# A change to a kernel

A Trainium2 kernel in raw Bass. Each change is traced through the code before it is run; then its result is given, and at the end why.

## The inputs

From the reference program:

~~~python
kernel_name = 'mk_cond_resid_d2_seqx_r4_488e15'
~~~

The reference program's inputs, by name, type and shape:

~~~text
x: float32 [4, 512, 256]
cond_1024: float32 [4, 256]
L0_cond_base_up: float32 [256, 256]
L0_cond_base_down: float32 [256, 256]
L0_cond_ln_gamma: float32 [256]
L0_cond_ln_beta: float32 [256]
L0_cond_W1: float32 [256, 256]
L0_cond_bias1: float32 [256]
L0_cond_W2: float32 [256, 8192]
L0_cond_bias2: float32 [8192]
L1_cond_Wx: float32 [256, 256]
L1_cond_Wh: float32 [256, 256]
L1_cond_b: float32 [256]
~~~

## The kernel

This version passes the check below. Parts that the changes do not touch are left out, as marked.

~~~python
from contextlib import ExitStack
import concourse.bass as bass
from concourse import mybir
F32 = mybir.dt.float32
BF16 = mybir.dt.bfloat16
ALU = mybir.AluOpType
ACT = mybir.ActivationFunctionType
AX = mybir.AxisListType
P = 128
RANK = 8
LN_EPS = 1e-5
TS = 16
PAIR = 2 * TS
NPART = 3
def adaptive_lowrank_then_recurrence(nc, x, cond, base_up, base_down, ln_gamma, ln_beta, W1, bias1, W2,
                                     bias2, Wx, Wh, b_rnn, out):
    B, T, D = x.shape
    K2 = D // P
    NTYPE = 4
    A1, B1, A2, B2 = range(NTYPE)
    Q = B * RANK
    WCOL = D * RANK
    CH = 512
    NCH = WCOL // CH
    HC = CH // 2
    NTT = T // P
    NTILE = T // TS
    NPAIR = NTILE // 2
    RING = 2 * PAIR
    TC = TS * B
    DH = HC // RANK
    W = 52
    BL = PAIR
    NBL = T // BL
    T0 = 2 * BL
    WARM = 16
    LAST = 8
    assert B * PAIR == P
    assert Q == 32 and K2 == 2 and D == 256 and T == 512 and NCH == 4
    with ExitStack() as ctx:
        def sb(name, shape, dt=F32):
            return ctx.enter_context(nc.sbuf_tensor(name, shape, dt))
        def sem(name):
            return ctx.enter_context(nc.semaphore(name))
        bank = [ctx.enter_context(nc.psum_tensor(f"bank{i}", [P, 512], F32)) for i in range(8)]
# ... lines 46 to 65 left out
        qsel = sb("qsel", [P, Q])
# ... lines 67 to 80 left out
        b1T = sb("b1T", [P, K2, NCH, Q])
# ... lines 82 to 86 left out
        v0_sb = sb("v0_sb", [P, B, BL])
        mid0 = sb("mid0", [P, K2, B, T0])
# ... lines 89 to 145 left out
        turn_ready = sem("turn_ready")
        b2d_ready = sem("b2d_ready")
        a1d_ready = sem("a1d_ready")
        a2T_psum = sem("a2T_psum")
        a2T_ready = sem("a2T_ready")
        b1T_psum = sem("b1T_psum")
        b1T_ready = sem("b1T_ready")
        u_psum = sem("u_psum")
        u_ready = sem("u_ready")
        v0_psum = sem("v0_psum")
        v0_ready = sem("v0_ready")
# ... lines 157 to 166 left out
        fmid_ready = sem("fmid_ready")
        fv_psum = sem("fv_psum")
        fv_ready = sem("fv_ready")
        fup_psum = sem("fup_psum")
# ... lines 171 to 183 left out
        l_ready = sem("l_ready")
        z_ready = sem("z_ready")
        y_ready = sem("y_ready")
        yT_ready = sem("yT_ready")
        o_ready = sem("o_ready")
        x2_packed = sem("x2_packed")
        packed = sem("packed")
        last_psum = sem("last_psum")
        last_ready = sem("last_ready")
        out_done = sem("out_done")
        block = ctx.enter_context(nc.Block())
        PLACE = {A2: 0, B2: 2, B1: 0, A1: 2}
        def wbank(j, c):
            return bank[PLACE[j] + c][:, 0:HC]
        def last_bank(h):
            return (wbank(A1, 1)[:, 0:P], bank[7][:, P:2 * P])[h]
        def turned(c):
            return bank[7 - c][:, P:2 * P].rearrange("p (e q) -> p e q", q=Q)
        def spread_out(j):
            return {A2: a1d, B1: b2d, A1: a1d, B2: b2d}[j]
        def hpre(m):
            return (bank[7], bank[3])[m][:, D + B * m:D + B * (m + 1)]
        def slot(pair, s):
            return (PAIR * pair + s) % RING
        def state_before(pair, s, k):
            return h_start[:, k] if pair == 0 and s == 0 else h_ring[:, k, slot(pair, s - 1)]
        def state_hi_before(pair, s, k):
            return h_start_hi[:, k] if pair == 0 and s == 0 else h_hi[:, k, slot(pair, s - 1)]
        SUMS, TURN, ROWS = 3, 4, 5
        FILL, TURN_ROWS = 10, 12
        U, DOWN, DOWN_U, V, UP, UP_V = range(6)
        DOWN_STEPS = {0: (U, 0, 0), 1: (U, 0, 1), 2: (DOWN, 0, 0), 3: (DOWN, 0, 1), 4: (DOWN, 1, 0), 5: (DOWN, 1, 1),
                      6: (DOWN_U, 0, 0), 7: (DOWN_U, 1, 0)}
        UP_STEPS = {0: (V, 0, 0), 1: (V, 0, 1), 2: (UP, 0, 0), 3: (UP, 0, 1), 6: (UP, 1, 0), 7: (UP, 1, 1),
                    8: (UP_V, 0, 0), 9: (UP_V, 1, 0)}
        FIRST_UP_STEPS = {i: what for i, what in UP_STEPS.items() if i >= 2}
        INPUTS = (11, 11, 0, 11, 10, 9)
        NUNIT = B * (NTT - 1)
        def block_of(tile):
            blk = (tile + 3) // 2 if tile % 2 else tile // 2 + 1
            return blk if blk < NBL else None
        def product_of(tile, i):
            if block_of(tile) is None:
                return None
            return (DOWN_STEPS if tile % 2 else UP_STEPS if tile else FIRST_UP_STEPS).get(i)
        def unit_of(u):
            return 1 + u // B, u % B
        def zbank(p, q, m):
            return bank[4 * p + 2 * q + m]
        def free_bank(tile, r):
            return bank[4 * (1 - tile % 2) + r]
        def fill_out(tile, r):
            return free_bank(tile, 1 + r)[:, P:2 * P]
        def rows_out(tile):
            return free_bank(tile, 3)[:, 2 * P:4 * P]
        def more_rows_out(h):
            return free_bank(0, h)[:, 2 * P:4 * P]
        EARLY = PAIR - LAST
        EARLY_SUMS, X2_LAST, EARLY_TURN, EARLY_ROWS = TS - LAST + 1, 3, 11, 12
        def early_rows():
            return bank[0][:, D:2 * D]
        def last_rows(k):
            return bank[1 + k][0:B * LAST, 0:P]
        def over_pairs(body):
            for pair in range(NPAIR):
                body(pair, pair == 0, pair == NPAIR - 1)
# ... lines 250 to 252 left out
            def load_x(n):
                sp.dma_start(x_sb[:, :, n], x[:, P * n:P * (n + 1)].rearrange("b p d -> p b d")).then_inc(ld_x[n], 16)
            def load_w2(j):
                for c in range(2):
                    for k in range(K2):
                        sp.dma_start(w2_sb[:, k, j, 2 * CH * c:2 * CH * (c + 1)],
                                     w2v[k, :, j, 2 * CH * c:2 * CH * (c + 1)]).then_inc(ld_w2[j][c][k], 16)
# ... lines 260 to 273 left out
            def write_pair(done_pair):
                sp.wait_ge(o_ready, done_pair + 1)
                sp.dma_start(out[:, PAIR * done_pair:PAIR * (done_pair + 1), :], o_sb[:]).then_inc(out_done, 16)
            def output(pair, first, last):
                if not first:
                    write_pair(pair - 1)
                if last:
                    sp.wait_ge(o_ready, pair + 1)
                    for b in range(B):
                        sp.dma_start(out[b, PAIR * pair:PAIR * pair + EARLY, :], o_sb[PAIR * b:PAIR * b + EARLY]).then_inc(
                            out_done, 16)
                    sp.wait_ge(last_ready, K2)
                    sp.dma_start(out[:, PAIR * pair + EARLY:PAIR * (pair + 1), :], o_last[:]).then_inc(out_done, 16)
# ... lines 287 to 289 left out
        def _(pool):
# ... lines 291 to 302 left out
            rows = NTYPE * 2 * NCH
            nc.gpsimd.tensor_copy(quadrant[:], ident[0:rows, 0:rows].unsqueeze(2).broadcast_to([rows, rows, Q])).then_inc(
                quadrant_ready, 1)
            count = [2]
            def then_wait(ins):
                count[0] += 1
                ins.then_inc(pool_step, 1)
                pool.wait_ge(pool_step, count[0])
            def parts(src, dst):
                then_wait(nc.gpsimd.tensor_copy(dst[0][:], src[:]))
                then_wait(nc.gpsimd.tensor_tensor(wres[:, 0], src[:], dst[0][:], ALU.subtract))
                then_wait(nc.gpsimd.tensor_copy(dst[1][:], wres[:, 0]))
                then_wait(nc.gpsimd.tensor_tensor(wres[:, 1], wres[:, 0], dst[1][:], ALU.subtract))
                return nc.gpsimd.tensor_copy(dst[2][:], wres[:, 1])
            nc.gpsimd.memset(h_start[:, :, B:W], 0.0).then_inc(pad_ready, 1)
# ... lines 318 to 335 left out
        def _(act):
# ... lines 337 to 347 left out
            for m in range(K2):
                nc.scalar.copy(h_start[:, m, 0:B], bank[7][:, B * m:B * (m + 1)]).then_inc(h_ready, 1)
            for k in range(K2):
                act.wait_ge(tr_ready, k + 1)
                nc.scalar.copy(xT[:, k, :, 0:T0], bank[6 - k][:, 0:B * T0].rearrange("p (b t) -> p b t", b=B)).then_inc(
                    tr_moved, 1)
            for m in range(K2):
                act.wait_ge(hpre_ready, m + 1)
                nc.scalar.activation(gT[:, m, :], hpre(m), ACT.Gelu).then_inc(g_ready, 1)
            act.wait_ge(a2T_psum, 1)
            nc.scalar.copy(a2T[:, 0], turned(0)).then_inc(a2T_ready, 1)
            act.wait_ge(upT_psum, 1)
            nc.scalar.copy(upT[:].rearrange("p k n -> p (k n)"), bank[7][:]).then_inc(upT_ready, 1)
            for m in range(K2):
                act.wait_ge(mid_psum, m + 1)
                nc.scalar.activation(mid0[:, m].rearrange("p b t -> p (b t)"), bank[4 + m][:, 0:B * T0],
                                     ACT.Gelu).then_inc(mid_ready, 1)
            act.wait_ge(b1T_psum, 1)
            nc.scalar.copy(b1T[:, 0], turned(0)).then_inc(b1T_ready, 1)
            WX_PARTS = {0: (1, 0), 1: (1, 1), 7: (2, 0), 8: (2, 1)}
            def part_of_wx(i, k):
                if i == 0 and k == 0:
                    act.wait_ge(ld_wx, 16)
                if i > 0:
                    act.wait_ge(wx_rest, K2 * (i - 1) + k + 1)
                src = wx_sb[:, k] if i == 0 else wres[:, i - 1, k]
                nc.scalar.copy(wxp[i][:, k], src).then_inc(wx_part if i < 2 else wxp_ready, 1)
            for k in range(K2):
                part_of_wx(0, k)
            def x_part1(col0):
                nc.scalar.copy(xp[0][:], x2T[:, :, bass.ds(col0, TC)]).then_inc(xp1_ready, 1)
            def x_part2(tile_no):
                act.wait_ge(xr_ready, tile_no)
                nc.scalar.copy(xp[1][:], x_res[:]).then_inc(xp2_ready, 1)
            def move_rows(done_pair):
                act.wait_ge(yT_ready, K2 * (done_pair + 1))
                if not (isinstance(done_pair, int) and done_pair == 0):
                    act.wait_ge(out_done, 16 * done_pair)
                nc.scalar.copy(o_sb[:], zbank(1, 0, 0)[:, D:2 * D]).then_inc(o_ready, 1)
            def move_early_rows(done_pair):
                act.wait_ge(yT_ready, K2 * (done_pair + 1))
                act.wait_ge(out_done, 16 * done_pair)
                nc.scalar.copy(o_sb[:], early_rows()).then_inc(o_ready, 1)
            def fill_mid(tile, m):
                act.wait_ge(fmid_psum, K2 * (block_of(tile) - 2) + m + 1)
                nc.scalar.activation(mid[:, m].rearrange("p b t -> p (b t)"), fill_out(tile, 1 + m), ACT.Gelu).then_inc(
                    fmid_ready, 1)
            def fill_more_rows(h):
                act.wait_ge(rows_psum, h + 1)
                nc.scalar.copy(xT[:, :, :, T0:P].rearrange("p k b (q r) -> p r k b q", r=2)[:, h],
                               more_rows_out(h).rearrange("p (k b q) -> p k b q", k=K2, b=B)).then_inc(rows_moved, 1)
            def fill_rows(tile):
                n, b = unit_of(tile)
                act.wait_ge(rows_psum, tile + 3)
                nc.scalar.copy(xT[:, :, b, P * n:P * (n + 1)],
                               rows_out(tile).rearrange("p (k t) -> p k t", k=K2)).then_inc(rows_moved, 1)
# ... lines 404 to 439 left out
        def _(dve):
            steps = [0]
            def then_wait(ins):
                steps[0] += 1
                ins.then_inc(dve_step, 1)
                dve.wait_ge(dve_step, steps[0])
            dve.wait_ge(ld_cond, 16)
            then_wait(nc.vector.bn_stats(stats[:], cond_sb[:]))
            nc.vector.bn_aggr(mv[:], stats[:]).then_inc(var_ready, 1)
            dve.wait_ge(std_ready, 1)
            then_wait(nc.vector.reciprocal(rstd[:], std[:]))
            then_wait(nc.vector.tensor_scalar(cn[:], cond_sb[:], mv[:, 0:1], rstd[:], ALU.subtract, ALU.mult))
            dve.wait_ge(ld_gb, 32)
            then_wait(nc.vector.tensor_tensor(cn[:], cn[:], gamma_sb[:], ALU.mult))
            nc.vector.tensor_tensor(cn[:], cn[:], beta_sb[:], ALU.add).then_inc(cn_ready, 1)
            dve.wait_ge(const_ready, 4)
            nc.vector.tensor_reduce(rmask[:], sel3[:].rearrange("p q r -> p r q"), AX.X, ALU.add)
            nc.vector.tensor_reduce(qmask[:], ident[:].rearrange("p (e q) -> p e q", q=Q), AX.X, ALU.add)
            nc.vector.tensor_reduce(qsel[:], ident[:].rearrange("p (e q) -> p q e", q=Q), AX.X, ALU.add)
            then_wait(nc.vector.tensor_reduce(bmask[:], sel3[:].rearrange("p (j b) r -> p b j r", b=B), AX.XY,
                                              ALU.add))
            dve.wait_ge(cT_psum, 1)
            nc.vector.tensor_copy(cT[:].rearrange("p k b -> p (k b)"),
                                  bank[2][:, 0:K2 * B]).then_inc(cT_ready, 1)
            dve.wait_ge(g_ready, 2)
            nc.vector.tensor_copy(gRep[:], gT[:].unsqueeze(3).broadcast_to([P, K2, B, RANK])).then_inc(grep_ready, 1)
            def keep_rank(j, c):
                dve.wait_ge(w_ready[j], c + 1)
                tmp = wmul[:, c].rearrange("p (d r) -> p d r", r=RANK)
                then_wait(nc.vector.tensor_tensor(
                    tmp, wbank(j, c).rearrange("p (d r) -> p d r", r=RANK),
                    rmask[:].unsqueeze(1).broadcast_to([P, DH, RANK]), ALU.mult))
                nc.vector.tensor_reduce(fac[j][:, c], tmp, AX.X, ALU.add).then_inc(fac_ready[j], 1)
                dve.wait_ge(fac_ready[j], c + 1)
            def keep_last_rank():
                half = DH // 2
                for h in range(2):
                    dve.wait_ge(w_ready[A1], 2 + h)
                    steps[0] += 1
                    nc.vector.tensor_tensor(
                        wmul[:, 1].rearrange("p (d r) -> p d r", r=RANK)[:, half * h:half * (h + 1)],
                        last_bank(h).rearrange("p (d r) -> p d r", r=RANK),
                        rmask[:].unsqueeze(1).broadcast_to([P, half, RANK]), ALU.mult).then_inc(dve_step, 1)
                dve.wait_ge(dve_step, steps[0])
                nc.vector.tensor_reduce(fac[A1][:, 1], wmul[:, 1].rearrange("p (d r) -> p d r", r=RANK), AX.X,
                                        ALU.add).then_inc(fac_ready[A1], 1)
                dve.wait_ge(fac_ready[A1], 2)
            def spread(dst, j, c):
                return nc.vector.tensor_tensor(dst[:, P * c:P * (c + 1)].rearrange("p (e n) -> p e n", e=NCH),
                                               fac[j][:, c].unsqueeze(1).broadcast_to([P, NCH, DH]),
                                               qmask[:].unsqueeze(2).broadcast_to([P, NCH, DH]), ALU.mult)
            def make_x2(n, t0, t1):
                return nc.vector.scalar_tensor_tensor(
                    out=x2T[:, n].rearrange("p (t b) -> p b t", b=B)[:, :, t0:t1], in0=xT[:, n, :, t0:t1], scalar=2.0,
                    in1=bank[4 + n][:, 0:B * BL].rearrange("p (b t) -> p b t", b=B)[:, :, t0:t1], op0=ALU.mult, op1=ALU.add)
            def residue(pair, s):
                q = s % 2
                for k in range(K2):
                    dve.wait_ge(h_ready, 2 * PAIR * pair + 2 * s + k + 1)
                    nc.vector.tensor_tensor(r_ring[:, k, q, 0:B], state_before(pair, s, k)[:, 0:B],
                                            state_hi_before(pair, s, k)[:, 0:B], ALU.subtract).then_inc(r_ready, 1)
                for k in range(K2):
                    dve.wait_ge(r_ready, 2 * PAIR * pair + 2 * s + k + 1)
                    nc.vector.tensor_tensor(l_ring[:, k, q, 0:B], r_ring[:, k, q, 0:B], r_hi[:, k, q, 0:B],
                                            ALU.subtract).then_inc(l_ready, 1)
            for c in range(2):
                keep_rank(A2, c)
                spread(a1d, A2, c).then_inc(turn_ready, 1)
            dve.wait_ge(a2T_psum, 2)
            nc.vector.tensor_copy(a2T[:, 1], turned(1)).then_inc(a2T_ready, 1)
            for c in range(2):
                keep_rank(B2, c)
            dve.wait_ge(u_psum, 1)
            nc.vector.tensor_tensor(u0_sb[:], bank[6][:, 0:B * T0].rearrange("p (b t) -> p b t", b=B),
                                    bmask[:].unsqueeze(2).broadcast_to([P, B, T0]), ALU.mult).then_inc(u_ready, 1)
            residue(0, 0)
            for c in range(2):
                keep_rank(B1, c)
                spread(b2d, B1, c).then_inc(turn_ready, 1)
            dve.wait_ge(b1T_psum, 2)
            nc.vector.tensor_copy(b1T[:, 1], turned(1)).then_inc(b1T_ready, 1)
            keep_rank(A1, 0)
            dve.wait_ge(v0_psum, 1)
            nc.vector.tensor_tensor(v0_sb[:], bank[6][:, 0:B * BL].rearrange("p (b t) -> p b t", b=B),
                                    bmask[:].unsqueeze(2).broadcast_to([P, B, BL]), ALU.mult).then_inc(v0_ready, 1)
            spread(a1d, A1, 0).then_inc(a1d_ready, 1)
            dve.wait_ge(up_psum, 1)
            make_x2(0, 0, TS).then_inc(x2_first, 1)
            keep_last_rank()
            dve.wait_ge(up_psum, 2)
            make_x2(1, 0, TS).then_inc(x2_first, 1)
            make_x2(0, TS, BL).then_inc(x2_next, 1)
            def x_res1(tile_no, col0):
                dve.wait_ge(xp1_ready, tile_no)
                nc.vector.tensor_tensor(x_res[:], x2T[:, :, bass.ds(col0, TC)], xp[0][:],
                                        ALU.subtract).then_inc(xr_ready, 1)
            def x_part3(tile_no):
                dve.wait_ge(xp2_ready, tile_no)
                nc.vector.tensor_tensor(xp[2][:], x_res[:], xp[1][:], ALU.subtract).then_inc(xp3_ready, 1)
            def output_sum(p, col0, in_pair, steps=TS):
                if p == 0 and not (isinstance(in_pair, int) and in_pair == 0):
                    dve.wait_ge(yT_ready, K2 * in_pair)
                for k in range(K2):
                    last = nc.vector.tensor_tensor(
                        y_sb[:, k, :, TS * p:TS * p + steps],
                        x2T[:, k, bass.ds(col0, steps * B)].rearrange("p (t b) -> p b t", b=B),
                        h_ring[:, k, slot(in_pair, TS * p):slot(in_pair, TS * p) + steps, 0:B].rearrange("p t b -> p b t"),
                        ALU.add)
                last.then_inc(y_ready, 1)
            def fill_factor(tile):
                blk = block_of(tile)
                if tile % 2:
                    dve.wait_ge(fu_psum, blk - 1)
                    dst, done = u_sb, fu_ready
                else:
                    dve.wait_ge(fv_psum, blk)
                    dst, done = v_sb, fv_ready
                nc.vector.tensor_tensor(dst[:], fill_out(tile, 0).rearrange("p (b t) -> p b t", b=B),
                                        bmask[:].unsqueeze(2).broadcast_to([P, B, BL]), ALU.mult).then_inc(done, 1)
            def fill_x2(tile, n):
                blk = block_of(tile)
                t0 = BL * blk
                dve.wait_ge(fup_psum, K2 * (blk - 1) + n + 1)
                nc.vector.scalar_tensor_tensor(
                    out=x2T[:, n].rearrange("p (t b) -> p b t", b=B)[:, :, t0:t0 + BL], in0=xT[:, n, :, t0:t0 + BL],
                    scalar=2.0, in1=fill_out(tile, 1 + n).rearrange("p (b t) -> p b t", b=B), op0=ALU.mult,
                    op1=ALU.add).then_inc(x2_fill, 1)
            PLACING = {6: (a1d, A1, 1, a1d_ready), 11: (b2d, B2, 0, b2d_ready), 12: (b2d, B2, 1, b2d_ready)}
            WX_REST = {0: (0, 0), 1: (0, 1), 7: (1, 0), 8: (1, 1)}
            def rest_of_wx(i, k):
                dve.wait_ge(wx_part, K2 * i + k + 1)
                src = wx_sb[:, k] if i == 0 else wres[:, 0, k]
                nc.vector.tensor_tensor(wres[:, i, k], src, wxp[i][:, k], ALU.subtract).then_inc(wx_rest, 1)
            def place(dst, j, c, done):
                spread(dst, j, c).then_inc(done, 1)
            def residues(pair, first, last):
                for s in range(PAIR):
                    tile, i = 2 * pair + s // TS, s % TS
                    if not (first and s == 0):
                        residue(pair, s)
                    if not (last and s >= TS):
                        if i == (3 if tile == 0 else 1):
                            x_res1(tile + 1, (PAIR * pair + TS * (s // TS + 1)) * B)
                        if i == (5 if tile == 0 else 2):
                            x_part3(tile + 1)
                    if s == SUMS and not first:
                        output_sum(1, (PAIR * pair - TS) * B, pair - 1)
                    if s == TS + SUMS:
                        output_sum(0, PAIR * pair * B, pair)
                    if tile == 0 and i in WX_REST:
                        rest_of_wx(*WX_REST[i])
                    if tile == 0 and i == 2:
                        dve.wait_ge(up_psum, 3)
                        make_x2(1, TS, BL).then_inc(x2_next, 1)
                    if tile == 0 and i in PLACING:
                        place(*PLACING[i])
                    if i == 4 and block_of(tile):
                        fill_factor(tile)
                    if i in (9, 10) and tile % 2 == 0 and block_of(tile):
                        fill_x2(tile, i - 9)
                    if last and s == TS + 1:
                        for k in range(K2):
                            nc.vector.tensor_copy(x2_last[:, k], x2T[:, k, (T - LAST) * B:T * B].rearrange(
                                "p (t b) -> p b t", b=B)).then_inc(x2_packed, 1)
                    if last and s == TS + EARLY_SUMS:
                        output_sum(1, (PAIR * pair + TS) * B, pair, TS - LAST)
                if last:
                    first_slot = slot(pair, EARLY)
                    for k in range(K2):
                        ins = nc.vector.tensor_copy(
                            h_last[:, k, :, 0:LAST - 1],
                            h_ring[:, k, first_slot:first_slot + LAST - 1, 0:B].rearrange("p t b -> p b t"))
                        ins.then_inc(packed, 1)
                    dve.wait_ge(last_psum, 1)
                    nc.vector.tensor_copy(o_last[:, 0:P], last_rows(0)).then_inc(last_ready, 1)
            over_pairs(residues)
        @block.tensor
        def _(pe):
            zeros_h = zeros[:].bitcast(BF16)
            pe.wait_ge(pool_step, 1)
            def keep_busy(n, spare=0):
                for _ in range(n):
                    nc.tensor.matmul(bank[spare][:, D:2 * D], zeros_h[:, 0:P], zeros_h[:, 0:D], start=True, stop=True,
                                     skip_group_check=True)
            def keep_busy_long(n, source=zeros_h):
                for _ in range(n):
                    nc.tensor.matmul(bank[0][:], source[:, 0:P], source[:, 0:1].broadcast_to([P, 2 * D]), start=True,
                                     stop=True, skip_group_check=True)
            keep_busy_long(WARM // 8, zeros)
            pe.wait_ge(const_ready, 4)
# ... lines 630 to 636 left out
            def bias_product(j, c):
                first = NCH * (2 * j + c)
                nc.tensor.matmul(wbank(j, c), quadrant[:, first:first + NCH].rearrange("r e q -> r (e q)"), bias2_sb[:],
                                 start=True, stop=False, skip_group_check=True)
            def columns(ps, b=B):
                return ps.rearrange("p (b t) -> p b t", b=b)
            def first_transposes(k):
                for b in range(B):
                    last = nc.tensor.transpose(bank[6 - k][:, T0 * b:T0 * (b + 1)], x_sb[0:T0, b, 0, P * k:P * (k + 1)],
                                               ident[0:T0, 0:T0])
                last.then_inc(tr_ready, 1)
            def base_down_product(m, k):
                pe.wait_ge(tr_moved, k + 1)
                nc.tensor.matmul(columns(bank[4 + m][:, 0:B * T0]), down_sb[:, k, P * m:P * (m + 1)], xT[:, k, :, 0:T0],
                                 start=(k == 0), stop=False, skip_group_check=True)
            def w_half_products(j, c, k):
                pe.wait_ge(ld_w2[j][c][k], 16)
                for e in range(NCH):
                    last = nc.tensor.matmul(wbank(j, c)[Q * e:Q * (e + 1), :], gRep[:, k].rearrange("p b r -> p (b r)"),
                                            w2_sb[:, k, j, HC * (NCH * c + e):HC * (NCH * c + e + 1)], start=False,
                                            stop=(k == K2 - 1), skip_group_check=True)
                if k == K2 - 1:
                    last.then_inc(w_ready[j], 1)
            def a1_last_bias(h):
                first = NCH * (2 * A1 + 1)
                nc.tensor.matmul(last_bank(h), quadrant[:, first:first + NCH].rearrange("r e q -> r (e q)"),
                                 bias2_sb[:, P * h:P * (h + 1)], start=True, stop=False, skip_group_check=True)
            def a1_last_products(k):
                pe.wait_ge(ld_w2[A1][1][k], 16)
                for h in range(2):
                    for e in range(NCH):
                        col0 = HC * (NCH + e) + P * h
                        last = nc.tensor.matmul(last_bank(h)[Q * e:Q * (e + 1)], gRep[:, k].rearrange("p b r -> p (b r)"),
                                                w2_sb[:, k, A1, col0:col0 + P], start=False, stop=(k == K2 - 1),
                                                skip_group_check=True)
                    if k == K2 - 1:
                        last.then_inc(w_ready[A1], 1)
            def w_products(j, c):
                for k in range(K2):
                    w_half_products(j, c, k)
            def turn_factor(j, done):
                for c in range(2):
                    nc.tensor.matmul(turned(c), spread_out(j)[:, P * c:P * (c + 1)],
                                     qsel[:].unsqueeze(1).broadcast_to([P, NCH, Q]), start=True, stop=True).then_inc(done, 1)
            def base_up_product(n, k):
                nc.tensor.matmul(columns(bank[4 + n][:, 0:B * BL]), upT[:, k, P * n:P * (n + 1)], mid0[:, k, :, 0:BL],
                                 start=(k == 0), stop=False, skip_group_check=True)
            def v0_product(k):
                ins = nc.tensor.matmul(columns(bank[6][:, 0:B * BL]), b1T[:, k].rearrange("p e q -> p (e q)"),
                                       mid0[:, k, :, 0:BL], start=(k == 0), stop=(k == K2 - 1))
                if k == K2 - 1:
                    ins.then_inc(v0_psum, 1)
            def strip_products(j, n, rhs, steps, done, t0=0, t1=None):
                times = slice(t0, t1 or steps)
                for e in range(NCH):
                    rows = slice(Q * e, Q * (e + 1))
                    last = nc.tensor.matmul(columns(bank[4 + n][rows, 0:B * steps])[:, :, times], fac[j][rows, n],
                                            rhs[rows, :, times], start=False, stop=True, skip_group_check=True)
                last.then_inc(done, 1)
            def a1_first_product(n, t0, t1):
                pe.wait_ge(fac_ready[A1], n + 1)
                strip_products(A1, n, v0_sb, BL, up_psum, t0, t1)
            def v_ahead():
                for k in range(K2):
                    ins = nc.tensor.matmul(columns(fill_out(0, 0)), b1T[:, k].rearrange("p e q -> p (e q)"),
                                           mid0[:, k, :, BL:2 * BL], start=(k == 0), stop=(k == K2 - 1))
                ins.then_inc(fv_psum, 1)
            pe.wait_ge(ld_x[0], 16)
            first_transposes(0)
            first_transposes(1)
            keep_busy_long(2)
            pe.wait_ge(ld_bias1, 16)
            pe.wait_ge(h_ready, 2)
            for m in range(K2):
                nc.tensor.matmul(hpre(m), bias1_sb[:, P * m:P * (m + 1)], ident[0:1, 0:1].broadcast_to([1, B]),
                                 start=True, stop=False, skip_group_check=True)
            pe.wait_ge(cn_ready, 1)
            for k in range(K2):
                last = nc.tensor.transpose(bank[2][:, B * k:B * (k + 1)], cn[:, P * k:P * (k + 1)],
                                           ident[0:B, 0:B])
            last.then_inc(cT_psum, 1)
            keep_busy_long(2)
# ... lines 719 to 722 left out
            for m in range(K2):
                for k in range(K2):
                    last = nc.tensor.matmul(hpre(m), w1_sb[:, k, P * m:P * (m + 1)], cT[:, k, :], start=False,
                                            stop=(k == K2 - 1), skip_group_check=True)
                last.then_inc(hpre_ready, 1)
            base_down_product(0, 1)
            for k in range(K2):
                base_down_product(1, k)
            pe.wait_ge(ld_bias2, 16)
            pe.wait_ge(quadrant_ready, 1)
            for c in range(2):
                bias_product(A2, c)
            pe.wait_ge(grep_ready, 1)
            w_products(A2, 0)
            bias_product(B2, 0)
            w_products(A2, 1)
            bias_product(B2, 1)
            w_products(B2, 0)
            pe.wait_ge(turn_ready, 2)
            turn_factor(A2, a2T_psum)
            bias_product(B1, 0)
            w_products(B2, 1)
            pe.wait_ge(a2T_ready, 2)
            for k in range(K2):
                last = nc.tensor.matmul(columns(bank[6][:, 0:B * T0]), a2T[:, k].rearrange("p e q -> p (e q)"),
                                        xT[:, k, :, 0:T0], start=(k == 0), stop=(k == K2 - 1))
            last.then_inc(u_psum, 1)
            pe.wait_ge(ld_up, 16)
            for i in range(K2 * K2):
                last = nc.tensor.transpose(bank[7][:, P * i:P * (i + 1)],
                                           up_sb[:, i % K2, P * (i // K2):P * (i // K2 + 1)], ident[:])
            last.then_inc(upT_psum, 1)
            bias_product(B1, 1)
            pe.wait_ge(u_ready, 1)
            for m in range(K2):
                pe.wait_ge(fac_ready[B2], m + 1)
                strip_products(B2, m, u0_sb, T0, mid_psum)
            w_products(B1, 0)
            bias_product(A1, 0)
            pe.wait_ge(upT_ready, 1)
            for n in range(K2):
                for k in range(K2):
                    pe.wait_ge(mid_ready, max(n, k) + 1)
                    base_up_product(n, k)
            w_products(B1, 1)
            a1_last_bias(0)
            keep_busy(3, 6)
            PAIRS6 = [(0, 0), (1, 0), (2, 0), (0, 1), (1, 1), (0, 2)]
            def bias_start(p, q, m):
                nc.tensor.matmul(zbank(p, q, m)[:, 0:TC // 2], b3h[:, P * m:P * (m + 1)], ones[:], start=True, stop=False,
                                 skip_group_check=True)
            def first_input_product(q, m, k):
                rhs = x2T[:, k, 0:TC].rearrange("p (t q b) -> p t q b", q=2, b=B)[:, :, q, :]
                return nc.tensor.matmul(zbank(0, q, m)[:, 0:TC // 2], wx_sb[:, k, P * m:P * (m + 1)], rhs, start=False,
                                        stop=False, skip_group_check=True)
            def input_product(p, n):
                q, m, i = n // 26, n // 13 % K2, n % 13
                zb = zbank(p, q, m)[:, 0:TC // 2]
                if i == 0:
                    bias_start(p, q, m)
                else:
                    k, (w, v) = (i - 1) // 6, PAIRS6[(i - 1) % 6]
                    rhs = xp[v][:, k].rearrange("p (t q b) -> p t q b", q=2, b=B)[:, :, q, :]
                    nc.tensor.matmul(zb, wxp[w][:, k, P * m:P * (m + 1)], rhs, start=False, stop=False,
                                     skip_group_check=True)
            def output_transpose(done_pair, n):
                if n == 0:
                    pe.wait_ge(y_ready, 2 * done_pair + 2)
                    if not (isinstance(done_pair, int) and done_pair == 0):
                        pe.wait_ge(o_ready, done_pair)
                nc.tensor.transpose(zbank(1, 0, 0)[:, D + P * n:D + P * (n + 1)],
                                    y_sb[:, n].rearrange("p b t -> p (b t)"), ident[:]).then_inc(yT_ready, 1)
            def early_transpose(done_pair, n):
                if n == 0:
                    pe.wait_ge(y_ready, 2 * done_pair + 2)
                    pe.wait_ge(o_ready, done_pair)
                nc.tensor.transpose(early_rows()[:, P * n:P * (n + 1)], y_sb[:, n].rearrange("p b t -> p (b t)"),
                                    ident[:]).then_inc(yT_ready, 1)
            def x2_last_rows(k, h):
                pe.wait_ge(x2_packed, k + 1)
                cols = slice(P // 2 * h, P // 2 * (h + 1))
                nc.tensor.matmul(last_rows(k)[:, cols], x2_last[:, k].rearrange("p b t -> p (b t)"), ident[:, cols], start=(h == 0),
                                 stop=False, skip_group_check=True)
            def state_last_rows(k):
                pe.wait_ge(packed, k + 1)
                pe.wait_ge(h_ready, 2 * PAIR * NPAIR + k + 1)
                nc.tensor.matmul(last_rows(k), h_last[:, k].rearrange("p b t -> p (b t)"), ident[:], start=False, stop=True,
                                 skip_group_check=True).then_inc(last_psum, 1)
            def fill_product(tile, what, c, k):
                blk = block_of(tile)
                t0 = BL * blk
                if what == U:
# ... lines 815 to 820 left out
                    if k == K2 - 1:
                        ins.then_inc(fu_psum, 1)
                if what == DOWN:
                    nc.tensor.matmul(columns(fill_out(tile, 1 + c)), down_sb[:, k, P * c:P * (c + 1)],
                                     xT[:, k, :, t0:t0 + BL], start=(k == 0), stop=False)
                if what == DOWN_U:
                    if c == 0:
                        pe.wait_ge(fu_ready, blk - 1)
                    if c == 0 and blk == 2:
                        pe.wait_ge(b2d_ready, K2)
                    nc.tensor.matmul(columns(fill_out(tile, 1 + c)), b2d[:, P * c:P * (c + 1)], u_sb[:], start=False,
                                     stop=True).then_inc(fmid_psum, 1)
                if what in (V, UP):
                    rhs = mid0[:, k, :, BL:2 * BL] if blk == 1 else mid[:, k]
                if what == V:
                    if k == 0:
                        pe.wait_ge(fmid_ready, K2 * (blk - 1))
                    ins = nc.tensor.matmul(columns(fill_out(tile, 0)), b1T[:, k].rearrange("p e q -> p (e q)"), rhs,
                                           start=(k == 0), stop=(k == K2 - 1))
                    if k == K2 - 1:
                        ins.then_inc(fv_psum, 1)
                if what == UP:
                    nc.tensor.matmul(columns(fill_out(tile, 1 + c)), upT[:, k, P * c:P * (c + 1)], rhs, start=(k == 0),
                                     stop=False)
                if what == UP_V:
                    if c == 0:
                        pe.wait_ge(fv_ready, blk)
                    if c == 0 and blk == 1:
                        pe.wait_ge(a1d_ready, K2)
                    nc.tensor.matmul(columns(fill_out(tile, 1 + c)), a1d[:, P * c:P * (c + 1)], v_sb[:], start=False,
                                     stop=True).then_inc(fup_psum, 1)
            def turn_more_rows(h):
                if h == 0:
                    pe.wait_ge(ld_xb, 16)
                    pe.wait_ge(x2_next, 2)
                for k in range(K2):
                    last = nc.tensor.transpose(more_rows_out(h)[:, P * k:P * (k + 1)], xb_sb[:, h, P * k:P * (k + 1)],
                                               ident[:])
                last.then_inc(rows_psum, 1)
            def turn_rows(tile):
                n, b = unit_of(tile)
                if b == 0:
                    pe.wait_ge(ld_x[n], 16)
                for k in range(K2):
                    last = nc.tensor.transpose(rows_out(tile)[:, P * k:P * (k + 1)], x_sb[:, b, n, P * k:P * (k + 1)],
                                               ident[:])
                last.then_inc(rows_psum, 1)
            def state_product(pair, s, part, k, m, rhs, stop=False):
                p, q = s // TS, s % 2
                col0 = B * (s % TS // 2)
                n = B if stop else W
                return nc.tensor.matmul(zbank(p, q, m)[:, col0:col0 + n], whp[part][:, k, P * m:P * (m + 1)],
                                        rhs[:, 0:n], start=False, stop=stop, skip_group_check=True)
            def high_products(pair, s):
                for k in range(K2):
                    pe.wait_ge(h_ready, 2 * PAIR * pair + 2 * s + k + 1)
                    for m in range(K2):
                        for part in range(NPART):
                            state_product(pair, s, part, k, m, state_hi_before(pair, s, k))
            def rest_products(pair, s):
                q = s % 2
                done = 2 * PAIR * pair + 2 * s
                closes = not (pair == 0 and s == 0)
                pe.wait_ge(r_ready, done + 1)
                for m in range(K2):
                    for part in range(2):
                        state_product(pair, s, part, 0, m, r_hi[:, 0, q, :])
                pe.wait_ge(r_ready, done + 2)
                for part in range(2):
                    state_product(pair, s, part, 1, 0, r_hi[:, 1, q, :])
                pe.wait_ge(l_ready, done + 1)
                state_product(pair, s, 0, 0, 0, l_ring[:, 0, q, :])
                pe.wait_ge(l_ready, done + 2)
                ins = state_product(pair, s, 0, 1, 0, l_ring[:, 1, q, :], stop=closes)
                if closes:
                    ins.then_inc(z_ready, 1)
                for part in range(2):
                    state_product(pair, s, part, 1, 1, r_hi[:, 1, q, :])
                state_product(pair, s, 0, 0, 1, l_ring[:, 0, q, :])
                ins = state_product(pair, s, 0, 1, 1, l_ring[:, 1, q, :], stop=closes)
                if closes:
                    ins.then_inc(z_ready, 1)
            def recurrence(pair, first, last):
                for s in range(PAIR):
# ... lines 905 to 920 left out
                    if tile == 0 and i == 1:
                        a1_first_product(1, TS, BL)
                    if made := product_of(tile, i):
                        fill_product(tile, *made)
                    if tile < NUNIT and i == TURN_ROWS:
                        turn_rows(tile)
                    if i >= FILL and not (last and p == 1):
                        if i == FILL:
                            pe.wait_ge(xp3_ready, tile + 1)
                            if p == 0 and not first:
                                pe.wait_ge(o_ready, pair)
                            if tile == 0:
                                pe.wait_ge(wxp_ready, K2)
                        e = i - FILL
                        for n in range(sum(INPUTS[:e]), sum(INPUTS[:e + 1])):
                            input_product(1 - p, n)
                    if last and p == 1 and X2_LAST <= i < X2_LAST + 2 * K2:
                        x2_last_rows(*divmod(i - X2_LAST, 2))
                    if last and p == 1 and EARLY_TURN <= i < EARLY_TURN + K2:
                        early_transpose(pair, i - EARLY_TURN)
                if last:
                    for k in range(K2):
                        state_last_rows(k)
            w_half_products(A1, 0, 0)
            pe.wait_ge(turn_ready, 2 * K2)
            turn_factor(B1, b1T_psum)
            w_half_products(A1, 0, 1)
            pe.wait_ge(b1T_ready, 2)
            for k in range(K2):
                v0_product(k)
            a1_last_bias(1)
            a1_last_products(0)
            v_ahead()
            pe.wait_ge(v0_ready, 1)
            a1_first_product(0, 0, BL)
            a1_last_products(1)
            pe.wait_ge(bp_ready, 1)
            pe.wait_ge(whp_ready, 1)
            pe.wait_ge(pad_ready, 4)
            for m in range(K2):
                bias_start(0, 0, m)
            high_products(0, 0)
            rest_products(0, 0)
            pe.wait_ge(ld_wx, 16)
            pe.wait_ge(x2_first, 1)
            for m in range(K2):
                first_input_product(0, m, 0)
            a1_first_product(1, 0, TS)
# ... lines 969 to 973 left out
_INS = ["x", "cond_1024", "L0_cond_base_up", "L0_cond_base_down", "L0_cond_ln_gamma", "L0_cond_ln_beta",
        "L0_cond_W1", "L0_cond_bias1", "L0_cond_W2", "L0_cond_bias2", "L1_cond_Wx", "L1_cond_Wh", "L1_cond_b"]
def kernel(**inputs):
# ... lines 977 to 982 left out
    for name in _INS:
        a = _np.ascontiguousarray(inputs[name])
        arrays[f"in_{name}"] = a
        args.append(nc.dram_tensor(f"in_{name}", a.shape, _mybir.dt.from_np(a.dtype), kind="ExternalInput").ap())
    shape = inputs["x"].shape
    args.append(nc.dram_tensor("out_0", shape, _mybir.dt.float32, kind="ExternalOutput").ap())
# ... lines 989 to 992 left out
~~~

## The check

Each version is built for the chip and then run in the instruction-level simulator with its race detector on. The run must end, and the outputs must be finite and agree with the reference within bounds. A version can fail by a data race, a semaphore race, a deadlock, NaN or inf, wrong values, a read of memory that it has not written, or a refusal by the build. The simulator fills memory that was never written with NaN and refuses most reads of bytes that still belong to an earlier tile. The race detector takes semaphore waits and drains, with what follows from them, as order. Queue order serves between TensorE's matmuls and transposes, except in the row-tile case below; on another engine it does not order a compute instruction's write after an earlier compute instruction's read, whatever the distance. It also counts as data races, when nothing orders them, two engines on one PSUM bank and 32-partition quadrant, reads included; two matmuls from different row tiles of one tiling mode into one bank and quadrant; and two Pool instructions in which different Q7 cores both read or both write the same 16 partitions, the cores being counted from each operand's start partition. A wait on an engine's compute instruction covers its earlier compute instructions. Most reads of SBUF or PSUM bytes last written under another tensor's name are refused, padding included.

## Change 1, to the kernel above

~~~diff
--- before.py
+++ after.py
@@ -196,9 +196,11 @@
         def wbank(j, c):
             return bank[PLACE[j] + c][:, 0:HC]
         def last_bank(h):
-            return (wbank(A1, 1)[:, 0:P], bank[7][:, P:2 * P])[h]
+            return (wbank(A1, 1)[:, 0:P], bank[6][:, 0:P])[h]
         def turned(c):
             return bank[7 - c][:, P:2 * P].rearrange("p (e q) -> p e q", q=Q)
+        def first_v(blk):
+            return bank[7][:, 2 * P * blk:2 * P * blk + B * BL]
         def spread_out(j):
             return {A2: a1d, B1: b2d, A1: a1d, B2: b2d}[j]
         def hpre(m):
@@ -364,7 +366,7 @@
                                      ACT.Gelu).then_inc(mid_ready, 1)
             act.wait_ge(b1T_psum, 1)
             nc.scalar.copy(b1T[:, 0], turned(0)).then_inc(b1T_ready, 1)
-            WX_PARTS = {0: (1, 0), 1: (1, 1), 7: (2, 0), 8: (2, 1)}
+            WX_PARTS = {1: (1, 0), 4: (1, 1), 7: (2, 0), 8: (2, 1)}
             def part_of_wx(i, k):
                 if i == 0 and k == 0:
                     act.wait_ge(ld_wx, 16)
@@ -520,7 +522,7 @@
             nc.vector.tensor_copy(b1T[:, 1], turned(1)).then_inc(b1T_ready, 1)
             keep_rank(A1, 0)
             dve.wait_ge(v0_psum, 1)
-            nc.vector.tensor_tensor(v0_sb[:], bank[6][:, 0:B * BL].rearrange("p (b t) -> p b t", b=B),
+            nc.vector.tensor_tensor(v0_sb[:], first_v(0).rearrange("p (b t) -> p b t", b=B),
                                     bmask[:].unsqueeze(2).broadcast_to([P, B, BL]), ALU.mult).then_inc(v0_ready, 1)
             spread(a1d, A1, 0).then_inc(a1d_ready, 1)
             dve.wait_ge(up_psum, 1)
@@ -548,13 +550,14 @@
                 last.then_inc(y_ready, 1)
             def fill_factor(tile):
                 blk = block_of(tile)
+                made = fill_out(tile, 0) if tile else first_v(1)
                 if tile % 2:
                     dve.wait_ge(fu_psum, blk - 1)
                     dst, done = u_sb, fu_ready
                 else:
                     dve.wait_ge(fv_psum, blk)
                     dst, done = v_sb, fv_ready
-                nc.vector.tensor_tensor(dst[:], fill_out(tile, 0).rearrange("p (b t) -> p b t", b=B),
+                nc.vector.tensor_tensor(dst[:], made.rearrange("p (b t) -> p b t", b=B),
                                         bmask[:].unsqueeze(2).broadcast_to([P, B, BL]), ALU.mult).then_inc(done, 1)
             def fill_x2(tile, n):
                 blk = block_of(tile)
@@ -565,7 +568,7 @@
                     scalar=2.0, in1=fill_out(tile, 1 + n).rearrange("p (b t) -> p b t", b=B), op0=ALU.mult,
                     op1=ALU.add).then_inc(x2_fill, 1)
             PLACING = {6: (a1d, A1, 1, a1d_ready), 11: (b2d, B2, 0, b2d_ready), 12: (b2d, B2, 1, b2d_ready)}
-            WX_REST = {0: (0, 0), 1: (0, 1), 7: (1, 0), 8: (1, 1)}
+            WX_REST = {1: (0, 0), 4: (0, 1), 7: (1, 0), 8: (1, 1)}
             def rest_of_wx(i, k):
                 dve.wait_ge(wx_part, K2 * i + k + 1)
                 src = wx_sb[:, k] if i == 0 else wres[:, 0, k]
@@ -593,7 +596,7 @@
                         make_x2(1, TS, BL).then_inc(x2_next, 1)
                     if tile == 0 and i in PLACING:
                         place(*PLACING[i])
-                    if i == 4 and block_of(tile):
+                    if i == (0 if tile == 0 else 4) and block_of(tile):
                         fill_factor(tile)
                     if i in (9, 10) and tile % 2 == 0 and block_of(tile):
                         fill_x2(tile, i - 9)
@@ -674,18 +677,20 @@
             def w_products(j, c):
                 for k in range(K2):
                     w_half_products(j, c, k)
-            def turn_factor(j, done):
-                for c in range(2):
-                    nc.tensor.matmul(turned(c), spread_out(j)[:, P * c:P * (c + 1)],
-                                     qsel[:].unsqueeze(1).broadcast_to([P, NCH, Q]), start=True, stop=True).then_inc(done, 1)
+            def turn_factor(j, c, done):
+                pe.wait_ge(turn_ready, 1 + c if j == A2 else 1 + K2 + c)
+                nc.tensor.matmul(turned(c), spread_out(j)[:, P * c:P * (c + 1)],
+                                 qsel[:].unsqueeze(1).broadcast_to([P, NCH, Q]), start=True, stop=True).then_inc(done, 1)
             def base_up_product(n, k):
                 nc.tensor.matmul(columns(bank[4 + n][:, 0:B * BL]), upT[:, k, P * n:P * (n + 1)], mid0[:, k, :, 0:BL],
                                  start=(k == 0), stop=False, skip_group_check=True)
-            def v0_product(k):
-                ins = nc.tensor.matmul(columns(bank[6][:, 0:B * BL]), b1T[:, k].rearrange("p e q -> p (e q)"),
-                                       mid0[:, k, :, 0:BL], start=(k == 0), stop=(k == K2 - 1))
-                if k == K2 - 1:
-                    ins.then_inc(v0_psum, 1)
+            def v_products(k):
+                for blk in range(2):
+                    ins = nc.tensor.matmul(columns(first_v(blk)), b1T[:, k].rearrange("p e q -> p (e q)"),
+                                           mid0[:, k, :, BL * blk:BL * (blk + 1)], start=(k == 0 and blk == 0),
+                                           stop=(k == K2 - 1), skip_group_check=True)
+                    if k == K2 - 1:
+                        ins.then_inc(v0_psum if blk == 0 else fv_psum, 1)
             def strip_products(j, n, rhs, steps, done, t0=0, t1=None):
                 times = slice(t0, t1 or steps)
                 for e in range(NCH):
@@ -696,11 +701,6 @@
             def a1_first_product(n, t0, t1):
                 pe.wait_ge(fac_ready[A1], n + 1)
                 strip_products(A1, n, v0_sb, BL, up_psum, t0, t1)
-            def v_ahead():
-                for k in range(K2):
-                    ins = nc.tensor.matmul(columns(fill_out(0, 0)), b1T[:, k].rearrange("p e q -> p (e q)"),
-                                           mid0[:, k, :, BL:2 * BL], start=(k == 0), stop=(k == K2 - 1))
-                ins.then_inc(fv_psum, 1)
             pe.wait_ge(ld_x[0], 16)
             first_transposes(0)
             first_transposes(1)
@@ -738,8 +738,8 @@
             w_products(A2, 1)
             bias_product(B2, 1)
             w_products(B2, 0)
-            pe.wait_ge(turn_ready, 2)
-            turn_factor(A2, a2T_psum)
+            for c in range(2):
+                turn_factor(A2, c, a2T_psum)
             bias_product(B1, 0)
             w_products(B2, 1)
             pe.wait_ge(a2T_ready, 2)
@@ -764,9 +764,11 @@
                 for k in range(K2):
                     pe.wait_ge(mid_ready, max(n, k) + 1)
                     base_up_product(n, k)
+            turn_factor(B1, 0, b1T_psum)
             w_products(B1, 1)
             a1_last_bias(0)
-            keep_busy(3, 6)
+            pe.wait_ge(b1T_ready, 1)
+            v_products(0)
             PAIRS6 = [(0, 0), (1, 0), (2, 0), (0, 1), (1, 1), (0, 2)]
             def bias_start(p, q, m):
                 nc.tensor.matmul(zbank(p, q, m)[:, 0:TC // 2], b3h[:, P * m:P * (m + 1)], ones[:], start=True, stop=False,
@@ -941,16 +943,12 @@
                 if last:
                     for k in range(K2):
                         state_last_rows(k)
-            w_half_products(A1, 0, 0)
-            pe.wait_ge(turn_ready, 2 * K2)
-            turn_factor(B1, b1T_psum)
-            w_half_products(A1, 0, 1)
+            turn_factor(B1, 1, b1T_psum)
+            w_products(A1, 0)
             pe.wait_ge(b1T_ready, 2)
-            for k in range(K2):
-                v0_product(k)
+            v_products(1)
             a1_last_bias(1)
             a1_last_products(0)
-            v_ahead()
             pe.wait_ge(v0_ready, 1)
             a1_first_product(0, 0, BL)
             a1_last_products(1)
~~~

### Trace

1. The diff, hunk by hunk.
   - `last_bank(1)` moves from bank 7 columns 128:256 to bank 6 columns 0:128. New `first_v(blk)` is bank 7, columns 0:128 for blk 0 and 256:384 for blk 1.
   - `WX_PARTS` on the Scalar queue: keys 0, 1 become 1, 4.
   - The `v0_sb` product on Vector reads `first_v(0)`, not bank 6.
   - `fill_factor(0)` reads `first_v(1)`, not bank 5.
   - `WX_REST` on Vector: keys 0, 1 become 1, 4.
   - `fill_factor` of tile 0 moves from i = 4 to i = 0.
   - `turn_factor` takes one c and waits on `turn_ready` itself.
   - `v0_product` and `v_ahead` merge into `v_products(k)`, two matmuls in bank 7 that increment `v0_psum` and `fv_psum`.
   - The `v_ahead` definition goes.
   - The A2 calls use the new form.
   - `turn_factor(B1, 0, ...)`, a wait on `b1T_ready` and `v_products(0)` move ahead. `keep_busy(3, 6)` goes.
   - The tail now issues `turn_factor(B1, 1, ...)`, `w_products(A1, 0)`, a wait on `b1T_ready` for 2 and `v_products(1)`. `v_ahead()` goes.

2. Turn semaphores. Vector increments `turn_ready` to 1, 2 after A2's two spreads and to 3, 4 after B1's. `1 + c if j == A2 else 1 + K2 + c` gives 1, 2 and 3, 4. For value 3, Vector needs `w_ready[B1]` at 1, and `w_products(B1, 0)` is issued before `turn_factor(B1, 0, ...)`. For value 4 it needs `w_products(B1, 1)`, issued before the second turn. No cycle appears.

3. Can either copy's increment satisfy `pe.wait_ge(b1T_ready, 1)`? Scalar copies `turned(0)` after `b1T_psum` reaches 1. Vector copies `turned(1)` only after `dve.wait_ge(b1T_psum, 2)`, and the second increment of `b1T_psum` comes from a matmul queued behind this very wait. Only Scalar's increment can meet it, and that closes the semaphore question.

4. Bank 7 before `v_products(0)`. The transposes of `up_sb` fill bank 7, and Scalar copies it out under `upT_ready`, which TensorE waits for. `turn_factor(B1, 0, ...)` then writes columns 128:256 and Scalar reads them. `b1T_ready` at 1 puts that read ahead of `v_products(0)`. `mid0` is covered by the waits on `mid_ready` up to 2. The early turn and the first v products are ordered.

5. Accumulation bits in bank 7. k = 0, blk = 0 has start=True, which by the Trainium skill's PSUM page clears the written bits of the whole bank in all four quadrants. k = 0, blk = 1 has start=False and finds columns 256:384 clear, so it overwrites. Between the two calls TensorE writes banks 1, 2, 3 and 6 (`w_products(B1, 1)`, `w_products(A1, 0)`, `a1_last_bias(0)`, `turn_factor(B1, 1, ...)`), never bank 7. At k = 1 both ranges have their bits set and accumulate. The values are right.

6. Now `v_products(1)` at the instruction level. With k = 1 the loop issues:
   - M0: a matmul into bank 7, columns 0:128, all 128 partitions, `then_inc(v0_psum)`.
   - M1: a matmul into bank 7, columns 256:384, all 128 partitions, `then_inc(fv_psum)`.
   
   Vector runs `keep_rank(A1, 0)`, then `dve.wait_ge(v0_psum, 1)`, then the `tensor_tensor` whose input is `first_v(0)`, bank 7 columns 0:128 on all partitions. Can that read overlap M1? The increment fires when M0 completes, and M1 is behind M0 in the queue. A wait on M0 covers matmuls earlier than M0, not M1.

7. A search for another order between M1 and that read. Vector's waits before it are `w_ready[A1]` at 1, raised by `w_products(A1, 0)` before `v_products(1)`; `b1T_psum` at 2, earlier still; and `v0_psum` at 1, raised by M0. None comes from M1. On the other side, nothing stands between M0 and M1: both are in one loop body with no wait. TensorE's next wait on Vector is `pe.wait_ge(v0_ready, 1)`, after M1, `a1_last_bias(1)` and `a1_last_products(0)`. Vector first waits on `fv_psum` in `fill_factor(0)`, long after this read. The pair is unordered both ways.

8. Do disjoint columns excuse it? The Trainium skill's page on PSUM says collisions go by bank and 32-partition quadrant: a TensorE write against a VectorE read raises the error also at disjoint columns. The check counts two engines on one bank and quadrant as a data race. Both accesses cover quadrants 0 to 3 of bank 7. In the earlier form `v0_product` wrote bank 6 and `v_ahead` wrote bank 5, so the read of bank 6 had no such neighbour.

9. Bank 6. `turn_factor(B1, 1, ...)` writes columns 128:256 after Vector's read of u, covered by `u_ready`. `a1_last_bias(1)` starts in columns 0:128 after `pe.wait_ge(b1T_ready, 2)`, so Vector's copy of `turned(1)` is over. `keep_last_rank` reads bank 3 at `w_ready[A1]` 2 and bank 6 at 3, while TensorE may write only the other bank. UP products at i = 2 reach bank 6 after `fac_ready[A1]` at 2, needed by `a1_first_product(1, ...)`. This bank is ordered.

10. `fill_factor(0)` at i = 0 waits for `fv_psum` at 1, raised by M1. The next bank 7 write seen is UP with c = 1 at i = 6. The recurrence's step code is partly left out. If it calls `rest_products` each step, the wait on `l_ready` covers this earlier Vector instruction. UP_V also waits for `fv_ready`. No fault shows here.

11. The Wx residues: at i = 1 and 4 Vector's `rest_of_wx` needs `wx_part` at 1 and 2, given before the recurrence. Scalar's parts at the same indices need `wx_rest` at 1 and 2. Scalar's loop is left out, but the printed semaphores form no cycle, and the parts keep their sequence.

12. Weighing. Bits, values, turn semaphores and bank 6 hold. The one fault is M1's write to bank 7 against Vector's read of `first_v(0)`, unordered whatever the timing, since `v0_psum` is raised one matmul too early to cover M1. It is met in the setup, before the recurrence. The forecast is a data race by PSUM bank conflict.

Verdict before the run: it fails with a data race (chance of passing: 4 in 100).

### Result

The version failed with a data race.

~~~text
PsumBankConflict: PSUM bank conflict (core 0): DVE READ(bank7) and the earlier PE WRITE(bank7) both use PSUM bank 7, partitions 0-31, and nothing orders them: the earlier instruction is PE instruction #121 and engine DVE is only synchronized with PE instructions through #120.
Prior Instruction I-7216 :  PE Matmult out=[dt.float32@bank7_set+256:[[512, 128], [1, 128]]] in=[dt.float32@mid0_set+288:[[512, 128], [64, 4], [1, 32]], dt.float32@b1T_set+128:[[256, 128], [1, 128]]] start_tensor_calc=False stop_tensor_calc=True tile_size=(128, 128) tile_position=(0, 0)  update:S[fv_psum]++1
Current Instruction I-2605 : DVE TensorTensor wait:S[v0_psum]>=1 out=[dt.float32@v0_sb_set:[[128, 128], [1, 128]]] in=[dt.float32@bank7_set:[[512, 128], [1, 128]], dt.float32@bmask_set:[[4, 128], [1, 4], [0, 32]]] op=AluOpType.mult  update:S[v0_ready]++1
~~~

## Trying a fix

Steps 6 and 7 found this fault: I-7216, PE #121, is M1 (bank 7, column 256, `fv_psum`); I-2605 is Vector's `first_v(0)` read, which `v0_psum` synchronizes only through M0, #120. The read must also wait for `fv_psum` at 1.

~~~diff
--- before.py
+++ after.py
@@ -523,4 +523,5 @@
             keep_rank(A1, 0)
             dve.wait_ge(v0_psum, 1)
+            dve.wait_ge(fv_psum, 1)
             nc.vector.tensor_tensor(v0_sb[:], first_v(0).rearrange("p (b t) -> p b t", b=B),
                                     bmask[:].unsqueeze(2).broadcast_to([P, B, BL]), ALU.mult).then_inc(v0_ready, 1)
~~~

The added wait puts both matmuls of `v_products(1)` before Vector's read. M1 needs nothing from Vector after M0, so no cycle arises, and the next `fv_psum` increment follows M1 on TensorE's own queue. The next printed bank 7 write, UP at i = 6, likely follows `fill_factor(0)` through `l_ready`. What remains is a fault hidden by the first one, likely in the left-out Scalar loop or step code; a pass is expected. Chance of passing: 88 in 100.

The patched version passed the check.

The run confirms that ordering the read after both matmuls lets the whole change pass; the patched version was not run on a chip. The patch cures the fault. It gives up only the start of Vector's read before the second matmul ends, an overlap that the rule forbids. The `v0_psum` wait beside it is now redundant. The forecast's order through `l_ready` rested on left-out step code.

## Why change 1 failed

The deciding rule goes by bank and 32-partition quadrant, so disjoint columns do not help; the check states it, and the Trainium skill's PSUM page measured it. Before the change `v0_product` wrote bank 6 and `v_ahead` bank 5, which kept the later write away from Vector's read. A chip would be exposed as well: the hardware does not arbitrate, raises `PSUM_COLLISION`, and colliding reads mostly return wrong data.

The trace in hindsight. Steps 6 to 8 decided it: two matmuls in one bank, the semaphore on the first, and a read released between them.

Step 5 is false where it says "Between the two calls TensorE writes banks 1, 2, 3 and 6". `w_products(B1, 1)` (bank 1) and `a1_last_bias(0)` (bank 3) are issued before `v_products(0)`. Between the calls only bank 6, by `turn_factor(B1, 1, ...)`, and bank 2, by `w_products(A1, 0)`, are written. Its conclusion on bank 7 stands.

Step 9 overstates where it says that during `keep_last_rank` "TensorE may write only the other bank": `bias_start(0, 0, m)` and the first state products write banks 0 and 1 and do not wait for that read. None of these writes touches the bank being read, so its conclusion on bank 6 stands.

Steps 10 and 11 leaned in part on left-out recurrence and Scalar lines. The pass of the patched version settles those doubts for the simulator, along with the turn semaphores and bank 6.

To carry over. When two products that used separate PSUM banks are packed into one bank, check that every matmul into that bank and quadrant is ordered before or after the read of the first product, not just the one that wrote its columns.
